# A change to a kernel

A Trainium2 kernel in raw Bass. Each change is traced through the code before it is run; then its result is given, and at the end why.

## The inputs

The reference program's inputs, by name, type and shape:

~~~text
dense_ctx: float32 [512, 16]
ids: int32 [512, 39]
tbl_0: float32 [12500, 16]
tbl_1: float32 [12500, 16]
tbl_2: float32 [1000, 16]
tbl_3: float32 [12500, 16]
tbl_4: float32 [1000, 16]
tbl_5: float32 [125000, 16]
tbl_6: float32 [12500, 16]
tbl_7: float32 [1250, 16]
tbl_8: float32 [1250, 16]
tbl_9: float32 [12500, 16]
tbl_10: float32 [1250, 16]
tbl_11: float32 [125000, 16]
tbl_12: float32 [12500, 16]
tbl_13: float32 [1000, 16]
tbl_14: float32 [1250, 16]
tbl_15: float32 [1250, 16]
tbl_16: float32 [1250, 16]
tbl_17: float32 [12500, 16]
tbl_18: float32 [12500, 16]
tbl_19: float32 [125000, 16]
tbl_20: float32 [125000, 16]
tbl_21: float32 [1000, 16]
tbl_22: float32 [12500, 16]
tbl_23: float32 [12500, 16]
tbl_24: float32 [1000, 16]
tbl_25: float32 [1000, 16]
tbl_26: float32 [1250, 16]
tbl_27: float32 [125000, 16]
tbl_28: float32 [1250, 16]
tbl_29: float32 [1000, 16]
tbl_30: float32 [1250, 16]
tbl_31: float32 [1250, 16]
tbl_32: float32 [1250, 16]
tbl_33: float32 [1250, 16]
tbl_34: float32 [1000, 16]
tbl_35: float32 [125000, 16]
tbl_36: float32 [1000, 16]
tbl_37: float32 [1000, 16]
tbl_38: float32 [125000, 16]
W_top1: float32 [208, 512]
b_top1: float32 [512]
W_top2: float32 [512, 256]
b_top2: float32 [256]
W_top3: float32 [256, 1]
L0_rec_W0: float32 [1521, 128]
L0_rec_W1: float32 [2496, 128]
~~~

## The kernel

This version passes the check below.

~~~python
from contextlib import ExitStack
import numpy as np
import concourse.bass as bass
from concourse import mybir
ALU = mybir.AluOpType
ACT = mybir.ActivationFunctionType
AX = mybir.AxisListType
F32 = mybir.dt.float32
F32R = mybir.dt.float32r
I32 = mybir.dt.int32
U32 = mybir.dt.uint32
P = 128
B = 512
F = 39
D = 16
HALF = 64
CB = 32
N = CB * D
CHUNKS = B // CB
DENSE = 16
M1, M2 = 512, 256
STEP = 8
FR = F + 1
QUADS = 4
SLOTS = FR * CB // P
GW = SLOTS * D
T0 = 7
DUOS = [[0, 1], [2, 3], [4, 5], [6]]
ND = len(DUOS)
G = 5
T1 = G * QUADS
SPREAD = [0]
WIDE = [1, 2, 3, 4]
SPREAD_FROM = [0, 14, 16, 37]
WIDE_FROM = [[2, 6], [30, 33], [10, 18], [22, 26]]
WHOLE = 2
VT = (G - 1) * QUADS
VG = G - 1
RING = 3
RING0 = 2
BUFS = 3
def is_v(n):
    return n % G != WHOLE
def v_count(n):
    return n // G * VG + n % G + (n % G < WHOLE)
def slot1(g):
    return QUADS * (VG if g == WHOLE else g - (g > WHOLE))
def rows_of(f):
    return [2 * QUADS * (f - STEP * q) + 2 * q for q in range(QUADS) if 0 <= f - STEP * q < 2 * STEP]
def pairs():
    order = [(f, f) for f in range(F)] + [(i, j) for i in range(F) for j in range(i + 1, F)]
    return [order[P * t:P * t + P] for t in range(T0)]
def build(nc, ids, table, select, w0a, w0b, mix, w1, wt1, bt1, wt2, bt2, wt3, dense, out):
    with ExitStack() as ctx:
        def sb(name, shape, dt=F32):
            return ctx.enter_context(nc.sbuf_tensor(name, shape, dt))
        def ps(name, shape):
            return ctx.enter_context(nc.psum_tensor(name, shape, F32))
        def sem(name):
            return ctx.enter_context(nc.semaphore(name))
        ids_sb = sb("ids_sb", [P, 1 + CHUNKS, SLOTS], I32)
        rows_sb = sb("rows_sb", [P, CHUNKS, SLOTS], U32)
        found = sb("found", [P, BUFS, 3, GW])
        x_rows = nc.dram_tensor("x_rows", (BUFS, 3, FR, N), F32, kind="Internal")
        x_wide = sb("x_wide", [P, len(WIDE), QUADS * N])
        x_parts = sb("x_parts", [P, BUFS, N], F32R)
        select_sb = sb("select_sb", [P, T0 + len(SPREAD), P], F32R)
        w0 = sb("w0", [P, T0, P])
        mix_sb = sb("mix_sb", [P, T0, F])
        w1_sb = sb("w1_sb", [P, T1, P])
        w1_hi = sb("w1_hi", [P, VT, P], F32R)
        w1_lo = sb("w1_lo", [P, VT, P], F32R)
        squares = sb("squares", [P, RING0, 2, N])
        z = sb("z", [P, RING, QUADS, N])
        z_hi = sb("z_hi", [P, RING, QUADS, N], F32R)
        z_lo = sb("z_lo", [P, RING, QUADS, N], F32R)
        staging = z[:, :, :, :].rearrange("p r a n -> p (r a n)")
        select_in = staging[:, 0:(T0 + len(SPREAD)) * P]
        w0b_sb = staging[:, (T0 + len(SPREAD)) * P:(2 * T0 + len(SPREAD)) * P]
        h = sb("h", [P, 2, N])
        direct = sb("direct", [HALF, N])
        cur1 = sb("cur1", [P, N])
        feat_a = sb("feat_a", [P, B])
        feat_b = sb("feat_b", [HALF + DENSE, B])
        wt1a_sb = sb("wt1a_sb", [P, M1])
        wt1b_sb = sb("wt1b_sb", [HALF + DENSE, M1])
        wt2_sb = sb("wt2_sb", [P, M1 // P, M2])
        wt3_sb = sb("wt3_sb", [P, M2 // P])
        bt1_sb = sb("bt1_sb", [P, M1 // P])
        bt2_sb = sb("bt2_sb", [P, M2 // P])
        y_sb = sb("y_sb", [1, B])
        spread = ps("spread", [P, QUADS, N])
        sums = ps("sums", [P, 2, N])
        acc0 = ps("acc0", [P, N])
        acc1 = ps("acc1", [P, N])
        hid1 = [z[:, 2, m, :] for m in range(M1 // P)]
        hid2 = [z[:, 0, m, :] for m in range(M2 // P)]
        hid1_acc = [sums[:, 0, :], sums[:, 1, :], acc0[:, :], spread[:, 0, :]]
        hid2_acc = [spread[:, 1 + m, :] for m in range(M2 // P)]
        y_acc = spread[0:1, 3, :]
        early, late = slice(0, B - CB), slice(B - CB, B)
        ids_in = sem("ids_in")
        select_in_done = sem("select_in_done")
        w0_in = sem("w0_in")
        mix_in = sem("mix_in")
        w1_in = sem("w1_in")
        mlp_in = sem("mlp_in")
        rows_ready = sem("rows_ready")
        select_ready = sem("select_ready")
        w0_ready = sem("w0_ready")
        mixed = sem("mixed")
        w1_hi_ready = sem("w1_hi_ready")
        w1_lo_ready = sem("w1_lo_ready")
        gathered = [sem(f"gathered_{b}") for b in range(BUFS)]
        found_hi_done = sem("found_hi_done")
        found_lo_done = sem("found_lo_done")
        rows_out = [sem(f"rows_out_{b}") for b in range(BUFS)]
        placed = [sem(f"placed_{b}") for b in range(BUFS)]
        wide_in = [sem(f"wide_in_{i}") for i in range(len(WIDE))]
        summed = sem("summed")
        squared = sem("squared")
        contracted0 = sem("contracted0")
        h_ready = sem("h_ready")
        evicted0 = sem("evicted0")
        reduced0 = sem("reduced0")
        spread_done = sem("spread_done")
        multiplied = sem("multiplied")
        half_multiplied = sem("half_multiplied")
        hi_done = sem("hi_done")
        half_hi_done = sem("half_hi_done")
        lo_done = sem("lo_done")
        contracted1_hi = sem("contracted1_hi")
        contracted1 = sem("contracted1")
        evicted1 = sem("evicted1")
        reduced1 = sem("reduced1")
        hid1_done = sem("hid1_done")
        hid1_relu = sem("hid1_relu")
        hid2_done = sem("hid2_done")
        hid2_relu = sem("hid2_relu")
        y_done = sem("y_done")
        y_ready = sem("y_ready")
        out_done = sem("out_done")
        def uses(c):
            return c // BUFS + 1
        def place(queue, c, half):
            b = c % BUFS
            queue.wait_ge(rows_out[b], 16 * uses(c))
            start = x_rows[b, half, 0, 0:1]
            queue.dma_start(x_parts[half:P:2, b, :].bitcast(F32),
                            bass.AP(start.tensor, start.offset, [[N, 2 * STEP], [STEP * N, QUADS], [1, N]])
                            ).then_inc(placed[b], 16)
        block = ctx.enter_context(nc.Block())
        @block.sync
        def _(sp):
            def lay_out(c):
                b = c % BUFS
                sp.wait_ge(found_lo_done, c + 1)
                start = x_rows[b, 0, 0, 0:1]
                sp.dma_start(bass.AP(start.tensor, start.offset, [[GW, P], [FR * N, 3], [1, GW]]),
                             found[:, b, :, :]).then_inc(rows_out[b], 16)
            def widen(c, i):
                if c:
                    sp.wait_ge(multiplied, G * (c - 1) + WIDE[i] + 1)
                def spread_row(parts, t, f, count):
                    sp.dma_start(x_wide[parts, i, t * N:(t + count) * N],
                                 x_rows[c % BUFS, 2, f:f + count, :].rearrange("f n -> (f n)").unsqueeze(0)
                                 .to_broadcast([parts.stop - parts.start, count * N])).then_inc(wide_in[i], 16)
                middle, outer = WIDE_FROM[i]
                spread_row(slice(32, 96), 0, middle, QUADS)
                if WIDE[i] == WHOLE:
                    spread_row(slice(0, 32), 0, middle, 1)
                    spread_row(slice(0, 32), 1, outer + 1, QUADS - 1)
                else:
                    spread_row(slice(0, 32), 0, outer, QUADS)
                spread_row(slice(96, P), 0, outer, QUADS)
            def bring(c):
                if c >= BUFS:
                    sp.wait_ge(placed[c % BUFS], 32 * uses(c - BUFS))
                    sp.wait_ge(multiplied, G * (c - BUFS + 1))
                lay_out(c)
                if c >= BUFS:
                    sp.wait_ge(spread_done, len(SPREAD) * (c - BUFS + 1))
                    sp.wait_ge(summed, ND * (c - BUFS + 1))
                place(sp, c, 0)
                if c:
                    place(sp, c, 1)
            sp.dma_start(ids_sb[:, :, :], ids).then_inc(ids_in, 16)
            sp.dma_start(w1_sb[:, :, :], w1).then_inc(w1_in, 16)
            for dst, src in ((wt1a_sb[:, :], wt1[HALF:HALF + P, :]),
                             (wt1b_sb[0:HALF, :], wt1[0:HALF, :]),
                             (wt1b_sb[HALF:, :], wt1[HALF + P:, :]),
                             (wt2_sb[:, :, :], wt2), (wt3_sb[:, :], wt3), (bt1_sb[:, :], bt1),
                             (bt2_sb[:, :], bt2), (feat_b[HALF:, :], dense)):
                sp.dma_start(dst, src).then_inc(mlp_in, 16)
            bring(0)
            widen(0, 0)
            widen(0, 1)
            bring(1)
            widen(0, 2)
            widen(0, 3)
            widen(1, 0)
            widen(1, 1)
            bring(2)
            widen(1, 2)
            widen(1, 3)
            for c in range(1, CHUNKS - 1):
                if c + 2 < CHUNKS:
                    bring(c + 2)
                for i in range(len(WIDE)):
                    widen(c + 1, i)
            sp.wait_ge(y_ready, 1)
            sp.dma_start(out, y_sb[:, :]).then_inc(out_done, 16)
            sp.wait_ge(out_done, 16)
        @block.gpsimd
        def _(pool):
            for c in range(CHUNKS):
                b = c % BUFS
                if c < 2:
                    pool.wait_ge(rows_ready, c + 1)
                if c >= BUFS:
                    pool.wait_ge(rows_out[b], 16 * uses(c - BUFS))
                for s in range(SLOTS):
                    pool.indirect_dma_start(
                        out=found[:, b, 2, s * D:s * D + D], out_offset=None, in_=table,
                        in_offset=bass.IndirectOffsetOnAxis(ap=rows_sb[:, c, s:s + 1], axis=0)
                    ).then_inc(gathered[b], 16)
        @block.scalar
        def _(act):
            def split(c):
                b = c % BUFS
                act.wait_ge(gathered[b], 16 * SLOTS * uses(c))
                nc.scalar.activation(found[:, b, 0, :].bitcast(F32R), found[:, b, 2, :],
                                     ACT.Copy).then_inc(found_hi_done, 1)
            def square(q):
                n = len(DUOS[q % ND])
                rows = slice(0, P) if n == 2 else slice(HALF, P)
                act.wait_ge(summed, q + 1)
                if q >= RING0:
                    act.wait_ge(contracted0, q - RING0 + 1)
                nc.scalar.activation(squares[rows, q % RING0, 0:n, :], sums[rows, 0:n, :], ACT.Square).then_inc(squared, 1)
            def evict0(c):
                par = c % 2
                act.wait_ge(contracted0, ND * (c + 1))
                if c >= 2:
                    act.wait_ge(multiplied, G * (c - 1))
                nc.scalar.activation(h[0:HALF, par, :], acc0[0:HALF, :], ACT.Relu, scale=0.5).then_inc(h_ready, 1)
                nc.scalar.activation(h[HALF:P, par, :], acc0[0:HALF, :], ACT.Relu, scale=0.5).then_inc(h_ready, 1)
                if c:
                    act.wait_ge(reduced0, c)
                nc.scalar.activation(direct[:, :], acc0[HALF:P, :], ACT.Relu, scale=0.5).then_inc(evicted0, 1)
            def evict1(c):
                act.wait_ge(contracted1, G * (c + 1))
                if c:
                    act.wait_ge(reduced1, c)
                nc.scalar.activation(cur1[:, :], acc1[:, :], ACT.Relu).then_inc(evicted1, 1)
            def high_part(n):
                act.wait_ge(multiplied, n + 1)
                if n >= RING and is_v(n - RING):
                    act.wait_ge(lo_done, v_count(n - RING))
                    act.wait_ge(contracted1_hi, v_count(n - RING))
                nc.scalar.activation(z_hi[:, n % RING], z[:, n % RING], ACT.Copy).then_inc(hi_done, 1)
            def hid1_act(m, batch):
                if m == 0 and batch == early:
                    act.wait_ge(mlp_in, 16 * 8)
                    act.wait_ge(contracted1, G * CHUNKS - 2)
                act.wait_ge(hid1_done, m + 1 + (M1 // P if batch == late else 0))
                nc.scalar.activation(hid1[m][:, batch], hid1_acc[m][:, batch], ACT.Relu,
                                     bias=bt1_sb[:, m:m + 1]).then_inc(hid1_relu, 1)
            def hid2_act(m, batch):
                act.wait_ge(hid2_done, m + 1 + (M2 // P if batch == late else 0))
                nc.scalar.activation(hid2[m][:, batch], hid2_acc[m][:, batch], ACT.Relu,
                                     bias=bt2_sb[:, m:m + 1]).then_inc(hid2_relu, 1)
            act.wait_ge(ids_in, 16)
            act.dma_start(select_in, select).then_inc(select_in_done, 16)
            act.dma_start(w0[:, :, :], w0a).then_inc(w0_in, 16)
            act.dma_start(w0b_sb, w0b).then_inc(w0_in, 16)
            act.dma_start(mix_sb[:, :, :], mix).then_inc(mix_in, 16)
            act.wait_ge(select_in_done, 16)
            nc.scalar.activation(select_sb[:, :, :].rearrange("p t m -> p (t m)"), select_in,
                                 ACT.Copy).then_inc(select_ready, 1)
            act.wait_ge(w1_in, 16)
            nc.scalar.activation(w1_hi[:, :, :], w1_sb[:, 0:VT, :], ACT.Copy).then_inc(w1_hi_ready, 1)
            split(0)
            place(act, 0, 1)
            for d in range(ND):
                square(d)
            split(1)
            evict0(0)
            act.wait_ge(half_multiplied, 1)
            nc.scalar.activation(z_hi[:, 0, 0:2], z[:, 0, 0:2], ACT.Copy).then_inc(half_hi_done, 1)
            act.wait_ge(multiplied, 1)
            nc.scalar.activation(z_hi[:, 0, 2:], z[:, 0, 2:], ACT.Copy).then_inc(hi_done, 1)
            for c in range(CHUNKS):
                for g in range(G):
                    n = G * c + g
                    if g == 0 and c < 2:
                        square(ND * (c + 1))
                    if g == 0 and c:
                        evict1(c - 1)
                    if n == 0:
                        high_part(1)
                    if g == 0 and c < 2:
                        square(ND * (c + 1) + 1)
                    if g < 2 and c + 1 < CHUNKS:
                        square(ND * (c + 1) + 2 + g)
                    if g > 2 and 0 < c < CHUNKS - 2:
                        square(ND * (c + 2) + g - 3)
                    if 0 < n < G * CHUNKS - 1 and is_v(n + 1):
                        high_part(n + 1)
                    if g == 2 and c + 1 < CHUNKS:
                        evict0(c + 1)
                    if g == 1 and c + 2 < CHUNKS:
                        split(c + 2)
                    if c == CHUNKS - 1 and g > 2:
                        for m in [[0, 1], [2, 3]][g - 3]:
                            hid1_act(m, early)
            hid2_act(0, early)
            evict1(CHUNKS - 1)
            hid2_act(1, early)
            for m in range(M1 // P):
                hid1_act(m, late)
            for m in range(M2 // P):
                hid2_act(m, late)
            act.wait_ge(y_done, 2)
            nc.scalar.activation(y_sb[:, :], y_acc, ACT.Copy).then_inc(y_ready, 1)
        @block.vector
        def _(dve):
            def split(c):
                b = c % BUFS
                dve.wait_ge(found_hi_done, c + 1)
                nc.vector.tensor_tensor(found[:, b, 1, :].bitcast(F32R), found[:, b, 2, :], found[:, b, 0, :],
                                        ALU.subtract).then_inc(found_lo_done, 1)
            def multiply(n):
                c, g = n // G, n % G
                if g == 0:
                    dve.wait_ge(h_ready, 2 * (c + 1))
                if g in SPREAD:
                    dve.wait_ge(spread_done, len(SPREAD) * c + SPREAD.index(g) + 1)
                    x = spread[:, :, :]
                else:
                    dve.wait_ge(wide_in[WIDE.index(g)], 16 * (4 if g == WHOLE else 3) * (c + 1))
                    x = x_wide[:, WIDE.index(g), :].rearrange("p (t n) -> p t n", n=N)
                if n >= RING and is_v(n - RING):
                    dve.wait_ge(lo_done, v_count(n - RING))
                elif n >= RING:
                    dve.wait_ge(contracted1, n - RING + 1)
                nc.vector.tensor_tensor(z[:, n % RING], x,
                                        h[:, c % 2, :].unsqueeze(1).to_broadcast([P, QUADS, N]),
                                        ALU.mult).then_inc(multiplied, 1)
            def low_part(n):
                dve.wait_ge(hi_done, v_count(n))
                if n >= RING and is_v(n - RING):
                    dve.wait_ge(contracted1, n - RING + 1)
                nc.vector.tensor_tensor(z_lo[:, n % RING], z[:, n % RING], z_hi[:, n % RING],
                                        ALU.subtract).then_inc(lo_done, 1)
            def reduce0(c):
                dve.wait_ge(evicted0, c + 1)
                nc.vector.tensor_reduce(feat_b[0:HALF, c * CB:c * CB + CB],
                                        direct[:, :].rearrange("p (b d) -> p b d", d=D), AX.X,
                                        ALU.add).then_inc(reduced0, 1)
            def reduce1(c):
                dve.wait_ge(evicted1, c + 1)
                nc.vector.tensor_reduce(feat_a[:, c * CB:c * CB + CB],
                                        cur1[:, :].rearrange("p (b d) -> p b d", d=D), AX.X,
                                        ALU.add).then_inc(reduced1, 1)
            dve.wait_ge(ids_in, 16)
            nc.vector.tensor_tensor(rows_sb[:, 0, :], ids_sb[:, 1, :], ids_sb[:, 0, :], ALU.add).then_inc(rows_ready, 1)
            nc.vector.tensor_tensor(rows_sb[:, 1:, :], ids_sb[:, 2:, :],
                                    ids_sb[:, 0:1, :].to_broadcast([P, CHUNKS - 1, SLOTS]),
                                    ALU.add).then_inc(rows_ready, 1)
            dve.wait_ge(w0_in, 32)
            nc.vector.tensor_tensor(w0[:, :, :], w0[:, :, :], w0b_sb.rearrange("p (t m) -> p t m", m=P),
                                    ALU.add).then_inc(w0_ready, 1)
            dve.wait_ge(mixed, 1)
            nc.vector.tensor_copy(w0[0:F, 0, :], acc1[0:F, 0:P]).then_inc(w0_ready, 1)
            split(0)
            dve.wait_ge(w1_hi_ready, 1)
            nc.vector.tensor_tensor(w1_lo[:, :, :], w1_sb[:, 0:VT, :], w1_hi[:, :, :],
                                    ALU.subtract).then_inc(w1_lo_ready, 1)
            dve.wait_ge(select_ready, 1)
            split(1)
            dve.wait_ge(h_ready, 2)
            dve.wait_ge(spread_done, 1)
            nc.vector.tensor_tensor(z[:, 0, 0:2], spread[:, 0:2, :],
                                    h[:, 0, :].unsqueeze(1).to_broadcast([P, 2, N]), ALU.mult).then_inc(half_multiplied, 1)
            nc.vector.tensor_tensor(z[:, 0, 2:], spread[:, 2:, :],
                                    h[:, 0, :].unsqueeze(1).to_broadcast([P, 2, N]), ALU.mult).then_inc(multiplied, 1)
            for c in range(CHUNKS):
                for g in range(G):
                    n = G * c + g
                    if n + 1 < G * CHUNKS:
                        multiply(n + 1)
                    if n == 2:
                        split(2)
                    if is_v(n):
                        low_part(n)
                    if n == 0:
                        reduce0(0)
                    if g == 1 and 0 < c < CHUNKS - 2:
                        split(c + 2)
                    if g == 1 and c:
                        reduce1(c - 1)
                    if g == G - 1 and c + 1 < CHUNKS:
                        reduce0(c + 1)
            reduce1(CHUNKS - 1)
        @block.tensor
        def _(pe):
            def add_up(q):
                c = q // ND
                if q % ND == 0:
                    pe.wait_ge(placed[c % BUFS], 32 * uses(c))
                if q:
                    pe.wait_ge(squared, q)
                for a, t in enumerate(DUOS[q % ND]):
                    last = nc.tensor.matmul(sums[:, a, :], select_sb[:, t, :], x_parts[:, c % BUFS, :],
                                            start=True, stop=True)
                last.then_inc(summed, 1)
            def keep_busy(acc, count):
                for _ in range(count):
                    nc.tensor.matmul(acc[:, :], select_sb[:, 0, :],
                                     select_sb[:, 0:N // P, :].rearrange("p t m -> p (t m)"), start=True, stop=True)
            def contract0(q):
                c, d = q // ND, q % ND
                if d == 0 and c:
                    pe.wait_ge(evicted0, c)
                pe.wait_ge(squared, q + 1)
                rows = slice(0, P) if d < ND - 1 else slice(HALF, P)
                for a, t in enumerate(DUOS[d]):
                    last = nc.tensor.matmul(acc0[:, :], w0[rows, t, :], squares[rows, q % RING0, a, :],
                                            start=(t == 0), stop=(t == T0 - 1))
                last.then_inc(contracted0, 1)
            def spread_out(n):
                c, i = n // G, SPREAD.index(n % G)
                if i:
                    pe.wait_ge(multiplied, G * c + SPREAD[i - 1] + 1)
                elif c:
                    pe.wait_ge(multiplied, G * (c - 1) + SPREAD[-1] + 1)
                for q in range(QUADS):
                    rows = slice(32 * q, 32 * q + 32)
                    last = nc.tensor.matmul(spread[:, q, :], select_sb[rows, T0 + i, :], x_parts[rows, c % BUFS, :],
                                            start=True, stop=True)
                last.then_inc(spread_done, 1)
            def contract1_hi(n):
                c, g, r = n // G, n % G, n % RING
                if g == 0 and c:
                    pe.wait_ge(evicted1, c)
                pe.wait_ge(*((hi_done, v_count(n)) if n else (half_hi_done, 1)))
                for a in range(QUADS):
                    t = slot1(g) + a
                    if n == 0 and a == 2:
                        pe.wait_ge(hi_done, 1)
                    nc.tensor.matmul(acc1[:, :], w1_hi[:, t, :], z_hi[:, r, a, :], start=(t == 0), stop=False)
                    last = nc.tensor.matmul(acc1[:, :], w1_lo[:, t, :], z_hi[:, r, a, :], start=False, stop=False)
                last.then_inc(contracted1_hi, 1)
            def contract1_lo(n):
                g, r = n % G, n % RING
                pe.wait_ge(lo_done, v_count(n))
                for a in range(QUADS):
                    last = nc.tensor.matmul(acc1[:, :], w1_hi[:, slot1(g) + a, :], z_lo[:, r, a, :],
                                            start=False, stop=(g == G - 1 and a == QUADS - 1))
                last.then_inc(contracted1, 1)
            def contract1_whole(n, beside):
                r = n % RING
                pe.wait_ge(multiplied, n + 1)
                nc.tensor.matmul(acc1[:, :], w1_sb[0:HALF, VT, :], z[0:HALF, r, 0, :], start=False, stop=False)
                if beside is not None:
                    contract0(beside)
                for a in range(1, QUADS):
                    last = nc.tensor.matmul(acc1[:, :], w1_sb[:, VT + a, :], z[:, r, a, :],
                                            start=False, stop=False)
                last.then_inc(contracted1, 1)
            def hid1_of(m, batch):
                cols = slice(m * P, m * P + P)
                if m == 0 and batch == early:
                    pe.wait_ge(mlp_in, 16 * 8)
                    pe.wait_ge(reduced0, CHUNKS)
                    pe.wait_ge(reduced1, CHUNKS - 1)
                    pe.wait_ge(squared, ND * CHUNKS)
                if m == 2 and batch == early:
                    pe.wait_ge(evicted0, CHUNKS)
                if m == 3 and batch == early:
                    pe.wait_ge(multiplied, G * CHUNKS)
                if batch == late:
                    pe.wait_ge(hid1_relu, m + 1)
                nc.tensor.matmul(hid1_acc[m][:, batch], wt1b_sb[:, cols], feat_b[:, batch],
                                 start=True, stop=False)
                nc.tensor.matmul(hid1_acc[m][:, batch], wt1a_sb[:, cols], feat_a[:, batch],
                                 start=False, stop=True).then_inc(hid1_done, 1)
            def hid2_of(m, batch):
                if batch == late:
                    pe.wait_ge(hid2_relu, m + 1)
                for k in range(M1 // P):
                    if m == 0:
                        pe.wait_ge(hid1_relu, k + 1 + (M1 // P if batch == late else 0))
                    last = nc.tensor.matmul(hid2_acc[m][:, batch], wt2_sb[:, k, m * P:m * P + P], hid1[k][:, batch],
                                            start=(k == 0), stop=(k == M1 // P - 1))
                last.then_inc(hid2_done, 1)
            def y_of(batch):
                for k in range(M2 // P):
                    pe.wait_ge(hid2_relu, k + 1 + (M2 // P if batch == late else 0))
                    last = nc.tensor.matmul(y_acc[:, batch], wt3_sb[:, k:k + 1], hid2[k][:, batch],
                                            start=(k == 0), stop=(k == M2 // P - 1))
                last.then_inc(y_done, 1)
            pe.wait_ge(w0_ready, 1)
            pe.wait_ge(mix_in, 16)
            for t in range(T0):
                last = nc.tensor.matmul(acc1[0:F, 0:P], mix_sb[:, t, :], w0[:, t, :],
                                        start=(t == 0), stop=(t == T0 - 1))
            last.then_inc(mixed, 1)
            pe.wait_ge(select_ready, 1)
            keep_busy(acc0, 36)
            add_up(0)
            spread_out(0)
            pe.wait_ge(w0_ready, 2)
            for d in range(ND):
                if d + 1 < ND:
                    add_up(d + 1)
                contract0(d)
            keep_busy(acc1, 14)
            pe.wait_ge(w1_in, 16)
            pe.wait_ge(w1_lo_ready, 1)
            add_up(ND)
            contract1_hi(0)
            add_up(ND + 1)
            contract0(ND)
            contract1_lo(0)
            contract1_hi(1)
            add_up(ND + 2)
            contract0(ND + 1)
            contract1_lo(1)
            add_up(ND + 3)
            contract0(ND + 2)
            contract1_whole(2, ND + 3)
            spread_out(G)
            contract1_hi(3)
            contract1_lo(3)
            contract1_hi(4)
            for c in range(1, CHUNKS):
                for g in range(G):
                    n = G * c + g
                    if n == G:
                        add_up(2 * ND)
                    if g == 0:
                        contract1_lo(n - 1)
                    if n == G:
                        add_up(2 * ND + 1)
                        contract0(2 * ND)
                    if (n + 2) % G in SPREAD and n + 2 < G * CHUNKS:
                        spread_out(n + 2)
                    if g < 2 and c + 1 < CHUNKS:
                        add_up(ND * (c + 1) + 2 + g)
                        contract0(ND * (c + 1) + 1 + g)
                    if g > 2 and c + 2 < CHUNKS:
                        add_up(ND * (c + 2) + g - 3)
                    if g == G - 1 and c + 2 < CHUNKS:
                        contract0(ND * (c + 2))
                    if c == CHUNKS - 1 and g >= 2:
                        for m in [[0], [1], [2, 3]][g - 2]:
                            hid1_of(m, early)
                    if g and is_v(n - 1):
                        contract1_lo(n - 1)
                    if n and is_v(n):
                        contract1_hi(n)
                    elif n:
                        contract1_whole(n, ND * (c + 1) + ND - 1 if c + 1 < CHUNKS else None)
            hid2_of(0, early)
            contract1_lo(G * CHUNKS - 1)
            hid2_of(1, early)
            pe.wait_ge(reduced1, CHUNKS)
            for m in range(M1 // P):
                hid1_of(m, late)
            y_of(early)
            for m in range(M2 // P):
                hid2_of(m, late)
            y_of(late)
def layout(inputs):
    ids = np.ascontiguousarray(inputs["ids"]).astype(np.int32)
    tables = [np.ascontiguousarray(inputs[f"tbl_{f}"]) for f in range(F)]
    fields = list(range(F)) + [F - 1]
    starts = np.cumsum([0] + [t.shape[0] for t in tables])[fields].astype(np.int32)
    by_slot = np.zeros((P, 1 + CHUNKS, SLOTS), np.int32)
    by_slot[:, 0] = np.repeat(starts, CB).reshape(P, SLOTS)
    for c in range(CHUNKS):
        by_slot[:, 1 + c] = ids[c * CB:c * CB + CB, fields].T.reshape(P, SLOTS)
    from_w0 = np.asarray(inputs["L0_rec_W0"]).reshape(F, F, P)
    w0a, w0b = np.zeros((2, T0 * P, P), np.float32)
    select = np.zeros((P, T0 + len(SPREAD), P), np.float32)
    mix = np.zeros((T0 * P, F), np.float32)
    for t, tile_pairs in enumerate(pairs()):
        for r, (i, j) in enumerate(tile_pairs, HALF if t == T0 - 1 else 0):
            w0a[t * P + r] = from_w0[i, j]
            if i != j:
                w0b[t * P + r] = from_w0[j, i]
            for f in (i, j):
                row = rows_of(f)[0]
                select[row:row + 2, t, r] = 1.0
                mix[t * P + r, f] = -1.0 if i != j else 2.0
    w1 = np.zeros((P, T1, P), np.float32)
    from_w1 = np.asarray(inputs["L0_rec_W1"]).reshape(F, HALF, P)
    for i, g in enumerate(SPREAD):
        for q in range(QUADS):
            for a in range(2):
                f = SPREAD_FROM[q] + 2 * i + a
                row = [r for r in rows_of(f) if r // 32 == q][0]
                select[row:row + 2, T0 + i, HALF * a:HALF * a + HALF] = 1.0
                w1[HALF * a:HALF * a + HALF, slot1(g) + q] = from_w1[f]
    for i, g in enumerate(WIDE):
        middle, outer = WIDE_FROM[i]
        for k in range(QUADS):
            first = g == WHOLE and k == 0
            for p in range(HALF if first else P):
                f = (middle if first or 32 <= p < 96 else outer) + k
                w1[p, slot1(g) + k] = from_w1[f, p % HALF]
    def by_tile(a):
        return np.ascontiguousarray(a.reshape(T0, P, -1).transpose(1, 0, 2))
    return {
        "ids": by_slot,
        "table": np.concatenate(tables),
        "select": select.reshape(P, (T0 + len(SPREAD)) * P),
        "w0a": by_tile(w0a),
        "w0b": by_tile(w0b).reshape(P, T0 * P),
        "mix": by_tile(mix),
        "w1": w1,
        "wt1": np.asarray(inputs["W_top1"]),
        "bt1": np.ascontiguousarray(np.asarray(inputs["b_top1"]).reshape(M1 // P, P).T),
        "wt2": np.ascontiguousarray(np.asarray(inputs["W_top2"]).reshape(M1 // P, P, M2).transpose(1, 0, 2)),
        "bt2": np.ascontiguousarray(np.asarray(inputs["b_top2"]).reshape(M2 // P, P).T),
        "wt3": np.ascontiguousarray(np.asarray(inputs["W_top3"]).reshape(M2 // P, P).T),
        "dense": np.ascontiguousarray(np.asarray(inputs["dense_ctx"]).T),
    }
def kernel(**inputs):
    import concourse.bacc as bacc
    from concourse.bass_utils import run_bass_kernel_spmd
    nc = bacc.Bacc("TRN2", target_bir_lowering=False, num_devices=1)
    arrays, args = {}, []
    for name, a in layout(inputs).items():
        arrays[f"in_{name}_dram"] = a
        args.append(nc.dram_tensor(f"in_{name}_dram", a.shape, mybir.dt.from_np(a.dtype), kind="ExternalInput").ap())
    args.append(nc.dram_tensor("out_0_dram", (1, B), F32, kind="ExternalOutput").ap())
    build(nc, *args)
    got = run_bass_kernel_spmd(nc, [arrays], core_ids=[0]).results[0]["out_0_dram"]
    return got.reshape(B, 1)
~~~

## The check

Each version is built for the chip and then run in the instruction-level simulator with its race detector on. The run must end, and the outputs must be finite and agree with the reference within bounds. A version can fail by a data race, a semaphore race, a deadlock, NaN or inf, wrong values, a read of memory that it has not written, or a refusal by the build. The simulator fills memory that was never written with NaN and refuses most reads of bytes that still belong to an earlier tile.

## Change 1, to the kernel above

~~~diff
--- before.py
+++ after.py
@@ -39,6 +39,8 @@
 RING = 3
 RING0 = 2
 BUFS = 3
+def tiles0(q):
+    return q // ND * T0 + q % ND * 2
 def is_v(n):
     return n % G != WHOLE
 def v_count(n):
@@ -180,18 +182,14 @@
                 lay_out(c)
                 if c >= BUFS:
                     sp.wait_ge(spread_done, len(SPREAD) * (c - BUFS + 1))
-                    sp.wait_ge(summed, ND * (c - BUFS + 1))
+                    sp.wait_ge(summed, T0 * (c - BUFS + 1))
                 place(sp, c, 0)
                 if c:
                     place(sp, c, 1)
             sp.dma_start(ids_sb[:, :, :], ids).then_inc(ids_in, 16)
+            sp.dma_start(w0[:, :, :], w0a).then_inc(w0_in, 16)
+            sp.dma_start(w0b_sb, w0b).then_inc(w0_in, 16)
             sp.dma_start(w1_sb[:, :, :], w1).then_inc(w1_in, 16)
-            for dst, src in ((wt1a_sb[:, :], wt1[HALF:HALF + P, :]),
-                             (wt1b_sb[0:HALF, :], wt1[0:HALF, :]),
-                             (wt1b_sb[HALF:, :], wt1[HALF + P:, :]),
-                             (wt2_sb[:, :, :], wt2), (wt3_sb[:, :], wt3), (bt1_sb[:, :], bt1),
-                             (bt2_sb[:, :], bt2), (feat_b[HALF:, :], dense)):
-                sp.dma_start(dst, src).then_inc(mlp_in, 16)
             bring(0)
             widen(0, 0)
             widen(0, 1)
@@ -203,6 +201,12 @@
             bring(2)
             widen(1, 2)
             widen(1, 3)
+            for dst, src in ((wt1a_sb[:, :], wt1[HALF:HALF + P, :]),
+                             (wt1b_sb[0:HALF, :], wt1[0:HALF, :]),
+                             (wt1b_sb[HALF:, :], wt1[HALF + P:, :]),
+                             (wt2_sb[:, :, :], wt2), (wt3_sb[:, :], wt3), (bt1_sb[:, :], bt1),
+                             (bt2_sb[:, :], bt2), (feat_b[HALF:, :], dense)):
+                sp.dma_start(dst, src).then_inc(mlp_in, 16)
             for c in range(1, CHUNKS - 1):
                 if c + 2 < CHUNKS:
                     bring(c + 2)
@@ -234,17 +238,25 @@
             def square(q):
                 n = len(DUOS[q % ND])
                 rows = slice(0, P) if n == 2 else slice(HALF, P)
-                act.wait_ge(summed, q + 1)
+                act.wait_ge(summed, tiles0(q + 1))
                 if q >= RING0:
-                    act.wait_ge(contracted0, q - RING0 + 1)
-                nc.scalar.activation(squares[rows, q % RING0, 0:n, :], sums[rows, 0:n, :], ACT.Square).then_inc(squared, 1)
+                    act.wait_ge(contracted0, tiles0(q - RING0 + 1))
+                nc.scalar.activation(squares[rows, q % RING0, 0:n, :], sums[rows, 0:n, :], ACT.Square).then_inc(squared, n)
+            def square_tile(t):
+                rows = slice(0, P) if t < T0 - 1 else slice(HALF, P)
+                act.wait_ge(summed, t + 1)
+                if t >= 2 * RING0:
+                    act.wait_ge(contracted0, t - 2 * RING0 + 1)
+                nc.scalar.activation(squares[rows, t // 2 % RING0, t % 2, :], sums[rows, t % 2, :],
+                                     ACT.Square).then_inc(squared, 1)
             def evict0(c):
                 par = c % 2
-                act.wait_ge(contracted0, ND * (c + 1))
+                act.wait_ge(contracted0, T0 * (c + 1))
                 if c >= 2:
                     act.wait_ge(multiplied, G * (c - 1))
                 nc.scalar.activation(h[0:HALF, par, :], acc0[0:HALF, :], ACT.Relu, scale=0.5).then_inc(h_ready, 1)
-                nc.scalar.activation(h[HALF:P, par, :], acc0[0:HALF, :], ACT.Relu, scale=0.5).then_inc(h_ready, 1)
+                if c:
+                    nc.scalar.activation(h[HALF:P, par, :], acc0[0:HALF, :], ACT.Relu, scale=0.5).then_inc(h_ready, 1)
                 if c:
                     act.wait_ge(reduced0, c)
                 nc.scalar.activation(direct[:, :], acc0[HALF:P, :], ACT.Relu, scale=0.5).then_inc(evicted0, 1)
@@ -272,8 +284,6 @@
                                      bias=bt2_sb[:, m:m + 1]).then_inc(hid2_relu, 1)
             act.wait_ge(ids_in, 16)
             act.dma_start(select_in, select).then_inc(select_in_done, 16)
-            act.dma_start(w0[:, :, :], w0a).then_inc(w0_in, 16)
-            act.dma_start(w0b_sb, w0b).then_inc(w0_in, 16)
             act.dma_start(mix_sb[:, :, :], mix).then_inc(mix_in, 16)
             act.wait_ge(select_in_done, 16)
             nc.scalar.activation(select_sb[:, :, :].rearrange("p t m -> p (t m)"), select_in,
@@ -282,8 +292,8 @@
             nc.scalar.activation(w1_hi[:, :, :], w1_sb[:, 0:VT, :], ACT.Copy).then_inc(w1_hi_ready, 1)
             split(0)
             place(act, 0, 1)
-            for d in range(ND):
-                square(d)
+            for t in range(T0):
+                square_tile(t)
             split(1)
             evict0(0)
             act.wait_ge(half_multiplied, 1)
@@ -379,6 +389,8 @@
                                     ALU.subtract).then_inc(w1_lo_ready, 1)
             dve.wait_ge(select_ready, 1)
             split(1)
+            dve.wait_ge(contracted0, T0)
+            nc.vector.tensor_scalar(h[HALF:P, 0, :], acc0[0:HALF, :], 0.5, 0.0, ALU.mult, ALU.max).then_inc(h_ready, 1)
             dve.wait_ge(h_ready, 2)
             dve.wait_ge(spread_done, 1)
             nc.vector.tensor_tensor(z[:, 0, 0:2], spread[:, 0:2, :],
@@ -388,20 +400,22 @@
             for c in range(CHUNKS):
                 for g in range(G):
                     n = G * c + g
+                    if g == G - 1 and 0 < c < CHUNKS - 1:
+                        reduce0(c + 1)
+                        reduce1(c - 1)
                     if n + 1 < G * CHUNKS:
                         multiply(n + 1)
-                    if n == 2:
-                        split(2)
                     if is_v(n):
                         low_part(n)
-                    if n == 0:
+                    if n == 2:
                         reduce0(0)
+                        split(2)
+                    if n == G + 1:
+                        reduce0(1)
                     if g == 1 and 0 < c < CHUNKS - 2:
                         split(c + 2)
-                    if g == 1 and c:
+                    if g == 1 and c == CHUNKS - 1:
                         reduce1(c - 1)
-                    if g == G - 1 and c + 1 < CHUNKS:
-                        reduce0(c + 1)
             reduce1(CHUNKS - 1)
         @block.tensor
         def _(pe):
@@ -409,12 +423,23 @@
                 c = q // ND
                 if q % ND == 0:
                     pe.wait_ge(placed[c % BUFS], 32 * uses(c))
-                if q:
-                    pe.wait_ge(squared, q)
+                pe.wait_ge(squared, tiles0(q))
                 for a, t in enumerate(DUOS[q % ND]):
                     last = nc.tensor.matmul(sums[:, a, :], select_sb[:, t, :], x_parts[:, c % BUFS, :],
                                             start=True, stop=True)
-                last.then_inc(summed, 1)
+                last.then_inc(summed, len(DUOS[q % ND]))
+            def add_up_tile(t):
+                if t == 0:
+                    pe.wait_ge(placed[0], 32)
+                if t >= 2:
+                    pe.wait_ge(squared, t - 1)
+                nc.tensor.matmul(sums[:, t % 2, :], select_sb[:, t, :], x_parts[:, 0, :],
+                                 start=True, stop=True).then_inc(summed, 1)
+            def contract0_tile(t):
+                pe.wait_ge(squared, t + 1)
+                rows = slice(0, P) if t < T0 - 1 else slice(HALF, P)
+                nc.tensor.matmul(acc0[:, :], w0[rows, t, :], squares[rows, t // 2 % RING0, t % 2, :],
+                                 start=(t == 0), stop=(t == T0 - 1)).then_inc(contracted0, 1)
             def keep_busy(acc, count):
                 for _ in range(count):
                     nc.tensor.matmul(acc[:, :], select_sb[:, 0, :],
@@ -423,12 +448,12 @@
                 c, d = q // ND, q % ND
                 if d == 0 and c:
                     pe.wait_ge(evicted0, c)
-                pe.wait_ge(squared, q + 1)
+                pe.wait_ge(squared, tiles0(q + 1))
                 rows = slice(0, P) if d < ND - 1 else slice(HALF, P)
                 for a, t in enumerate(DUOS[d]):
                     last = nc.tensor.matmul(acc0[:, :], w0[rows, t, :], squares[rows, q % RING0, a, :],
                                             start=(t == 0), stop=(t == T0 - 1))
-                last.then_inc(contracted0, 1)
+                last.then_inc(contracted0, len(DUOS[d]))
             def spread_out(n):
                 c, i = n // G, SPREAD.index(n % G)
                 if i:
@@ -475,7 +500,7 @@
                     pe.wait_ge(mlp_in, 16 * 8)
                     pe.wait_ge(reduced0, CHUNKS)
                     pe.wait_ge(reduced1, CHUNKS - 1)
-                    pe.wait_ge(squared, ND * CHUNKS)
+                    pe.wait_ge(squared, T0 * CHUNKS)
                 if m == 2 and batch == early:
                     pe.wait_ge(evicted0, CHUNKS)
                 if m == 3 and batch == early:
@@ -501,21 +526,23 @@
                     last = nc.tensor.matmul(y_acc[:, batch], wt3_sb[:, k:k + 1], hid2[k][:, batch],
                                             start=(k == 0), stop=(k == M2 // P - 1))
                 last.then_inc(y_done, 1)
+            pe.wait_ge(select_ready, 1)
             pe.wait_ge(w0_ready, 1)
             pe.wait_ge(mix_in, 16)
             for t in range(T0):
                 last = nc.tensor.matmul(acc1[0:F, 0:P], mix_sb[:, t, :], w0[:, t, :],
                                         start=(t == 0), stop=(t == T0 - 1))
             last.then_inc(mixed, 1)
-            pe.wait_ge(select_ready, 1)
-            keep_busy(acc0, 36)
-            add_up(0)
+            pe.wait_ge(found_hi_done, 1)
+            keep_busy(acc0, 21)
+            add_up_tile(0)
+            add_up_tile(1)
             spread_out(0)
             pe.wait_ge(w0_ready, 2)
-            for d in range(ND):
-                if d + 1 < ND:
-                    add_up(d + 1)
-                contract0(d)
+            for t in range(T0):
+                if t + 2 < T0:
+                    add_up_tile(t + 2)
+                contract0_tile(t)
             keep_busy(acc1, 14)
             pe.wait_ge(w1_in, 16)
             pe.wait_ge(w1_lo_ready, 1)
~~~

### Trace

1. The diff, hunk by hunk.
- `tiles0(q)`: new helper that turns a duo index into a tile count.
- `bring`: the `summed` threshold becomes `T0 * (c - BUFS + 1)`. The `w0a` and `w0b` loads move to SP (`w0_in`, `w0`, `w0b_sb` inside `z`).
- The eight `mlp_in` loads move behind `widen(1, 3)`.
- `square` counts in tiles; new `square_tile` touches `squares`, `sums`, `summed`, `contracted0`, `squared`.
- `evict0`: threshold `T0 * (c + 1)`; the write of `h[HALF:P]` is skipped for c = 0.
- ACT drops the two `w0` loads and calls `square_tile(0..6)`.
- DVE gains a `tensor_scalar` from `acc0[0:HALF, :]` (PSUM) into `h[HALF:P, 0, :]`, incrementing `h_ready`.
- DVE loop: `reduce0`, `reduce1` and `split(2)` move.
- PE: `add_up` and `contract0` count in tiles; new `add_up_tile`, `contract0_tile`; `hid1_of` threshold; the prologue is reordered, with `keep_busy(acc0, 21)` behind `found_hi_done`.

2. Counts. `tiles0` for q = 0..8 gives 0, 2, 4, 6, 7, 9, 11, 13, 14. `DUOS` lengths are 2, 2, 2, 1, so the running sums are 2, 4, 6, 7, which agree with `tiles0(q + 1)`. Chunk 0 adds 7 single increments to each of `summed`, `squared` and `contracted0`, equal to `tiles0(4)` = 7. `square(4)` needs `summed` ≥ 9, reached by `add_up(4)`, and `contracted0` ≥ `tiles0(3)` = 6, which covers tiles 4 and 5, the last readers of `squares` slot 0. `square(5)` needs `tiles0(4)` = 7 and so covers tile 6 in slot 1. In the middle, q = 30 gives `tiles0(31)` = 49 + 6 = 55. At the end `tiles0(64)` = 112 = `T0 * CHUNKS`. In `bring(3)` the threshold is 7, in `bring(15)` 91, the last add-up of chunk 12. The translated thresholds match the increments throughout.

3. The tile prologue on `sums` and `squares`. `N` = 512 fp32 is 2 KiB, so `sums[:, 0]` and `sums[:, 1]` are separate banks. Can `add_up_tile(t)` overwrite a bank that ACT still reads? It does `pe.wait_ge(squared, t - 1)`, which means tiles 0..t−2 are squared, and t−2 is the previous user of bank t % 2. For t = 6 the threshold is 5, tile 4. `square_tile(t)` for t ≥ 4 needs `contracted0` ≥ t − 3; slot `t // 2 % 2, t % 2` was last read by tile t−4, whose increment makes the count t − 3. Tile 6 writes and reads rows `HALF:P` on both sides. `add_up(4)` needs `squared` ≥ 7, which frees both banks.
Cycle test: the PE order is add 0, add 1, spread, add 2, contract 0, add 3, contract 1 and so on. Add 6 needs square 4, which needs `contracted0` ≥ 1 and `summed` ≥ 5, both issued earlier on PE. Square 6 needs `contracted0` ≥ 3, issued before add 5. No cycle forms.

4. The prologue order on PE. `select_ready` now comes first and depends only on ACT's own load. `found_hi_done` ≥ 1 comes from ACT `split(0)`, which needs the gathers and `w1_in`, none of them behind PE. `keep_busy(acc0, 21)` writes `acc0` before any reader exists, and `contract0_tile(0)` restarts it with `start=True`. `w0_ready` ≥ 2 still stands before the first read of the patched `w0`, and before `keep_busy(acc1, 14)`. The moved `w0` loads are still awaited by `dve.wait_ge(w0_in, 32)`, the full count of two DMAs, and DVE writes `z` only afterwards. The `mlp_in` readers keep `wait_ge(mlp_in, 16 * 8)`.

5. The new DVE instruction. Operands: one PSUM input, an fp32 SBUF output, two immediates; max(0.5·x, 0) equals Relu with scale 0.5. The input has 64 partitions from 0 and the output 64 from 64. Whether the builder accepts that shift on VectorE, the Trainium skill does not say, so nothing here rests on it. Its wait is `dve.wait_ge(contracted0, T0)`, count 7, so the data in `acc0` is complete.

6. Who else touches `acc0` at count 7? `evict0(0)` does `act.wait_ge(contracted0, T0 * (c + 1))`, also 7, then runs `activation(h[0:HALF, par, :], acc0[0:HALF, :], ...)`, then `activation(direct[:, :], acc0[HALF:P, :], ...)`. Does anything order the ACT read of `acc0[0:HALF]` against the DVE read of `acc0[0:HALF]`? Before it, DVE waits on `select_ready`, `found_hi_done` ≥ 2 (in `split(1)`) and `contracted0` ≥ 7. ACT raises `found_hi_done` to 2 in its `split(1)`, immediately before `evict0(0)`, so this orders DVE only after that split. On ACT, `evict0(0)` waits on `contracted0` alone, since `c >= 2` and `if c` are both false. `dve.wait_ge(h_ready, 2)` comes after the `tensor_scalar`. Both reads are released by the same events, and no semaphore stands between them. `acc0` is [128, 512] fp32, one bank, and both read quadrants 0 and 1. The Trainium skill, "PSUM — Partial Sum Buffer", states that two engines on one bank and quadrant at once raise `PSUM_COLLISION`, a ScalarE read against a VectorE read included. The ACT read for `direct` takes quadrants 2 and 3, which that page calls clean against a read of other quadrants. The pair on quadrants 0 and 1 is an unordered bank conflict on every schedule.

7. The reuse of `acc0` after the DVE read. `contract0(4)` overwrites it after `pe.wait_ge(evicted0, 1)`, which covers ACT only. Is the DVE read covered? `contract1_hi(0)` precedes it on PE and waits on `half_hi_done`, which follows `half_multiplied`, which follows `h_ready` ≥ 2. That count needs the DVE increment, so the overwrite is ordered. `h_ready` itself: chunk 0 gives one increment from ACT and one from DVE, and the next come from `evict0(1)`, far behind `multiplied`. The total stays 2·(c + 1), and the threshold 2 needs both.

8. The moved reductions. `reduce0(0)` runs at n = 2 after `multiply(3)`; ACT `evict0(1)` at c = 0, g = 2 follows `high_part(3)` and needs `reduced0` ≥ 1. `multiply(3)` and `reduce0(0)` need nothing from ACT beyond that point. `split(2)` was issued by ACT at g = 1. `reduce0(1)` at n = 6 precedes the need of `evict0(2)` at n = 7. For c = 1..14 at g = 4, `reduce0(c + 1)` follows `evict0(c + 1)` at g = 2, and `reduce1(c - 1)` follows `evict1(c - 1)` at g = 0. `evict1(c)` needs `reduced1` ≥ c at chunk c + 1, g = 0, supplied at chunk c, g = 4. Totals: `reduce0` 0, 1, 2..15, which is 16; `reduce1` 0..13, then 14 at n = 76, then 15, also 16. `hid1_of(0, early)` at n = 77 needs `reduced1` ≥ 15, given at n = 76 after `low_part(76)`, which needs `contracted1` ≥ 74, issued earlier on PE. The overwrites of `direct` and `cur1` keep their waits.

9. Weighing. Counts, slot reuse and the reductions close. One fault stands, from step 6: the new VectorE read of `acc0[0:HALF, :]` and the ScalarE read of the same bank and quadrants in `evict0(0)` have no order between them, and they are met once, at the end of chunk 0's first layer. A refusal of the partition shift in step 5 would come earlier but is not shown by the printed lines. The forecast is a PSUM bank conflict reported as a data race.

Verdict before the run: it fails with a data race (chance of passing: 17 in 100).

### Result

The version failed with a data race.

~~~text
PsumBankConflict: PSUM bank conflict (core 0): Activation READ(acc0) and the earlier DVE READ(acc0) both use PSUM bank 6, partitions 0-31, and nothing orders them: the earlier instruction is DVE instruction #8 and engine Activation is only synchronized with DVE instructions through #5.
Prior Instruction I-1626 : DVE TensorScalarPtr wait:S[contracted0]>=7 out=[dt.float32@h_set+65536:[[1024, 64], [1, 512]]] in=[dt.float32@acc0_set:[[512, 64], [1, 512]], 0.5, 0] op0=AluOpType.mult reverse0=False op1=AluOpType.max reverse1=False apply_transpose=False is_tensor_scalar_addr=False is_scalar_tensor_tensor=False is_tensor_tensor_scan=False negate_second_output=False  update:S[h_ready]++1
Current Instruction I-1011 : ACT Activation wait:S[contracted0]>=7 out=[dt.float32@h_set:[[1024, 64], [1, 512]]] in=[dt.float32@acc0_set:[[512, 64], [1, 512]], 0, 0.5, 0] func=ActivationFunctionType.Relu  update:S[h_ready]++1
~~~

## Trying a fix

Step 6 found it: the Activation READ is `evict0(0)` writing `h[0:HALF]`, the DVE READ is the `tensor_scalar`, both released by `contracted0` ≥ 7 on bank 6. DVE must wait for that first ACT read, whose completion already raises `h_ready` to 1.

~~~diff
--- before.py
+++ after.py
@@ -391,4 +391,5 @@
             split(1)
             dve.wait_ge(contracted0, T0)
+            dve.wait_ge(h_ready, 1)
             nc.vector.tensor_scalar(h[HALF:P, 0, :], acc0[0:HALF, :], 0.5, 0.0, ALU.mult, ALU.max).then_inc(h_ready, 1)
             dve.wait_ge(h_ready, 2)
~~~

Only ACT's first activation can raise `h_ready` to 1, so the two reads of `acc0[0:HALF]` now run in order. ACT's following `direct` read uses partitions 64-127, other quadrants. ACT does not wait for DVE here, so no cycle forms, and `h_ready` still totals 2 for chunk 0. The reuse by `contract0(4)` stays covered through `half_hi_done`. The remaining risk is a second fault in the moved reductions or tile counts; their recount closes, so passing is likely. Chance of passing: 90 in 100.

The patched version passed the check.

The run confirms that waiting for `h_ready` ≥ 1 clears the conflict and that no second fault shows; the patched version was not run on a chip. The patch cures the fault and keeps the VectorE instruction, giving up only the overlap of the two `h` writes. "DVE must wait" is too strong: a ScalarE wait for the `tensor_scalar`, before the first activation of `evict0(0)`, would also order the pair.

## Why change 1 failed

The rule comes from the Trainium skill, "PSUM — Partial Sum Buffer": two engines may not access one bank and quadrant at once, read against read included. In the passing kernel VectorE never touched `acc0`; ScalarE made both reads of `acc0[0:HALF, :]`, so they ran on one engine.

By that page the run on a chip goes wrong where the reads overlap: `PSUM_COLLISION`, status 1004, and mostly wrong data read (not run).

The trace in hindsight. Step 6 decided it, with the right pair, threshold and rule. One sentence of step 4 is inexact: `select_ready` does not depend only on ACT's own load, since `act.wait_ge(ids_in, 16)`, on a load that SP issues, stands before it; nothing there is behind PE, so the step's conclusion holds. The doubt of step 5 is settled for the build: the shift from partitions 0-63 to 64-127 on VectorE was accepted, since I-1626 reached the simulator; its behaviour on a chip is not run. The patched version keeps that instruction, the tile counts, the prologue and the moved reductions, which agrees with steps 2, 3, 4, 7 and 8 as far as the simulator goes.

To carry over. When part of a PSUM evacuation moves to a second engine, list every access by another engine to that bank and quadrant that may run at the same time, reads and writes alike. Two reads by different engines of one bank and quadrant, released at one semaphore count, still need an order between them.
